# A change to a kernel

A Trainium2 kernel in Tile for eight cores. Each change is traced through the code before it is run; then its result is given, and at the end why.

## The inputs

From the reference program:

~~~python
kernel_name = 'mk_metaformer_d1_conv_nhwc512_r4_15d77f'
_drawn_inputs = setup_float32
def setup_float32(seed: int=0):
    np.random.seed(seed)
    _w = jnp.asarray
    def _rec_inputs():
        import jax
        import jax.numpy as jnp
        _gk = jax.random.key(0)
        x = -0.000125 + 0.9999 * jax.random.normal(jax.random.fold_in(_gk, 1), (16, 16, 16, 128), jnp.float32)
        return x
    x = _rec_inputs()
    def _L0_conv_setup():
        import jax, jax.numpy as jnp
        import numpy as np
        GROUPS = 8
        STRIDES = (1, 1)
        DILATION = (1, 1)
        key = jax.random.key(0)
        k1, k2, k3 = jax.random.split(key, 3)
        inputs = jax.random.normal(k1, (16, 16, 16, 128), dtype=jnp.float32)
        kernel = jax.random.normal(k2, (3, 3, 128 // GROUPS, 128), dtype=jnp.float32) * 0.05
        bias = jax.random.normal(k3, (128,), dtype=jnp.float32) * 0.05
        return {'inputs': inputs, 'kernel': kernel, 'bias': bias}
    _L0_conv_all = _L0_conv_setup()
    _L0_conv_in = {k: v for k, v in _L0_conv_all.items() if k in ('kernel', 'bias')}
    del _L0_conv_all
    def _L0_ffn_setup():
        import jax, jax.numpy as jnp
        import numpy as np
        B, S, D, H, E, K = (2, 512, 128, 256, 8, 2)
        def _moe(x, router_w, w_gate, w_up, w_down):
            bsz, seq, d = x.shape
            flat = x.reshape(-1, d)
            logits = flat @ router_w.T
            topk_vals, topk_idx = jax.lax.top_k(logits, K)
            topk_w = jax.nn.softmax(topk_vals, axis=-1)
            s = flat.shape[0]
            dense_w = jnp.zeros((s, E), dtype=flat.dtype).at[jnp.arange(s)[:, None], topk_idx].add(topk_w)
            g = jnp.einsum('sd,edh->esh', flat, w_gate)
            u = jnp.einsum('sd,edh->esh', flat, w_up)
            y = jnp.einsum('esh,ehd->esd', jax.nn.silu(g) * u, w_down)
            out = jnp.einsum('esd,se->sd', y, dense_w)
            return out.reshape(bsz, seq, d)
        key = jax.random.key(0)
        k1, k2, k3, k4, k5 = jax.random.split(key, 5)
        return {'x': jax.random.normal(k1, (B, S, D), dtype=jnp.float32), 'router_w': jax.random.normal(k2, (E, D), dtype=jnp.float32) * D ** (-0.5), 'w_gate': jax.random.normal(k3, (E, D, H), dtype=jnp.float32) * D ** (-0.5), 'w_up': jax.random.normal(k4, (E, D, H), dtype=jnp.float32) * D ** (-0.5), 'w_down': jax.random.normal(k5, (E, H, D), dtype=jnp.float32) * H ** (-0.5)}
    _L0_ffn_all = _L0_ffn_setup()
    _L0_ffn_in = {k: v for k, v in _L0_ffn_all.items() if k in ('router_w', 'w_gate', 'w_up', 'w_down')}
    del _L0_ffn_all
    return {'x': x, 'L0_conv_kernel': _L0_conv_in['kernel'], 'L0_conv_bias': _L0_conv_in['bias'], 'L0_ffn_router_w': _L0_ffn_in['router_w'], 'L0_ffn_w_gate': _L0_ffn_in['w_gate'], 'L0_ffn_w_up': _L0_ffn_in['w_up'], 'L0_ffn_w_down': _L0_ffn_in['w_down']}
def setup_float32(seed=0):
    import zlib
    import numpy as np
    out = dict(_drawn_inputs(seed))
    spreads = {}
    factors = {}
    for name, (base, spread) in spreads.items():
        noise = np.random.default_rng([zlib.crc32(name.encode()), seed]).standard_normal(out[name].shape)
        drawn = base * np.exp(spread * noise) if base else spread * noise
        out[name] = jnp.asarray(drawn.astype(out[name].dtype))
    for name, factor in factors.items():
        out[name] = (out[name] * factor).astype(out[name].dtype)
    return out
def setup_inputs():
    return {k: jnp.asarray(v).astype(jnp.bfloat16) for k, v in setup_float32(0).items()}
~~~

## The kernel

This version passes the check below.

~~~python
import concourse.bass as bass
from concourse import mybir
from concourse.libnrt import (
    PhysicalAddress,
    get_dma_mask_from_physical,
    logical_to_physical_core_id,
)
BF = mybir.dt.bfloat16
F32 = mybir.dt.float32
ACT = mybir.ActivationFunctionType
ALU = mybir.AluOpType
ENG = mybir.EngineType
NE = 8
NT = 4
NWARM = 5
def input_shard_spec():
    return {"x": (("core_a", "core_b", "hbm"), None, None, None)}
def kernel(tc, ins, outs):
    nc = tc.nc
    x, ck, cb = ins["x"], ins["L0_conv_kernel"], ins["L0_conv_bias"]
    rw, wg, wu, wd = (
        ins["L0_ffn_router_w"],
        ins["L0_ffn_w_gate"],
        ins["L0_ffn_w_up"],
        ins["L0_ffn_w_down"],
    )
    out = outs[0]
    with (
        tc.sbuf_pool(name="const", bufs=1) as const,
        tc.sbuf_pool(name="ffn", bufs=4) as ffn,
        tc.psum_pool(name="pm", bufs=2) as pm,
        tc.psum_pool(name="pg", bufs=2) as pg,
        tc.psum_pool(name="pu", bufs=2) as pu,
        tc.psum_pool(name="po", bufs=2) as po,
        tc.manual_schedule(engines={ENG.PE, ENG.DVE, ENG.Activation, ENG.Pool}),
    ):
        recv = const.tile([128, 8, NT, 128], BF, name="recv")
        res = const.tile([128, NT, 128], BF, name="res")
        kst = const.tile([128, 9, 128], BF, name="kst")
        warm = const.tile([128, 512], BF, name="warm")
        nc.vector.memset(warm[:], 0.0)
        xs = [const.tile([128, 2, 128], BF, name=f"xs{b}") for b in range(2)]
        xv = x.rearrange("b (t h) w c -> b (h w) t c", t=2)
        nc.sync.dma_start(out=xs[0][:, 0], in_=xv[0][:, 0])
        nc.scalar.dma_start(out=xs[0][:, 1], in_=xv[0][:, 1])
        nc.vector.memset(kst[:], 0.0)
        nc.scalar.dma_start(out=kst[0:16], in_=ck.rearrange("kh kw i o -> i (kh kw) o"))
        nc.sync.dma_start(out=xs[1][:], in_=xv[1])
        bias = const.tile([128, 128], BF, name="bias")
        nc.sync.dma_start(out=bias[:], in_=cb[:].partition_broadcast(128))
        rwT = const.tile([128, NE], BF, name="rwT")
        wgs = const.tile([128, NE, 256], BF, name="wgs")
        wus = const.tile([128, NE, 256], BF, name="wus")
        wds = const.tile([128, NE, 2, 128], BF, name="wds")
        wgv, wuv = wg.rearrange("e d h -> d e h"), wu.rearrange("e d h -> d e h")
        wdv = wd.rearrange("e (p c) d -> p e c d", c=2)
        nc.sync.dma_start(out=wgs[:, 0:2], in_=wgv[:, 0:2])
        with nc.allow_non_contiguous_dma("small transposed router load"):
            nc.sync.dma_start(out=rwT[:], in_=rw.rearrange("e d -> d e"))
        nc.sync.dma_start(out=wgs[:, 2:4], in_=wgv[:, 2:4])
        nc.sync.dma_start(out=wus[:, 0:4], in_=wuv[:, 0:4])
        nc.sync.dma_start(out=wds[:, 0:4], in_=wdv[:, 0:4])
        nc.sync.dma_start(out=wgs[:, 4:8], in_=wgv[:, 4:8])
        nc.sync.dma_start(out=wus[:, 4:8], in_=wuv[:, 4:8])
        nc.sync.dma_start(out=wds[:, 4:8], in_=wdv[:, 4:8])
        ident = const.tile([128, 128], BF, name="ident")
        avg = const.tile([128, 128], BF, name="avg")
        zsel = const.tile([128, 240], BF, name="zsel")
        shl = const.tile([128, 8, 16], BF, name="shl")
        shr = const.tile([128, 8, 16], BF, name="shr")
        xpad = [[const.tile([128, 288], BF, name=f"xpad{b}_{kw}") for kw in range(3)] for b in range(2)]
        eps1 = const.tile([128, 1], F32, name="eps1")
        eps2 = const.tile([128, 1], F32, name="eps2")
        scr = const.tile([128, 1], F32, name="scr")
        mhalf = const.tile([128, NT, 1], F32, name="mhalf")
        nc.vector.memset(eps1[:], 1e-6)
        nc.vector.memset(eps2[:], 1e-5)
        nc.vector.memset(mhalf[:], -0.5)
        nc.vector.memset(avg[:], 1.0 / 128)
        for b in range(2):
            for kw in range(3):
                nc.vector.memset(xpad[b][kw][:, 0:16], 0.0)
                nc.vector.memset(xpad[b][kw][:, 272:288], 0.0)
        nc.gpsimd.memset(zsel[:], 0.0)
        nc.gpsimd.affine_select(out=zsel[:], in_=zsel[:], compare_op=ALU.not_equal, fill=1.0,
                                base=112, pattern=[[-1, 240]], channel_multiplier=1)
        nc.gpsimd.memset(ident[:], 0.0)
        nc.gpsimd.affine_select(out=ident[:], in_=ident[:], compare_op=ALU.not_equal, fill=1.0,
                                base=0, pattern=[[-1, 128]], channel_multiplier=1)
        nc.gpsimd.memset(shl[:], 0.0)
        nc.gpsimd.memset(shr[:], 0.0)
        nc.gpsimd.affine_select(out=shl[:, :, 1:16], in_=shl[:, :, 1:16], compare_op=ALU.not_equal, fill=1.0,
                                base=0, pattern=[[-16, 8], [-1, 15]], channel_multiplier=1)
        nc.gpsimd.affine_select(out=shr[:, :, 0:15], in_=shr[:, :, 0:15], compare_op=ALU.not_equal, fill=1.0,
                                base=-1, pattern=[[-16, 8], [-1, 15]], channel_multiplier=1)
        perm = [shl[:].rearrange("p h w -> p (h w)"), ident[:], shr[:].rearrange("p h w -> p (h w)")]
        wps = pg.tile([128, 512], F32, name="wps", tag="pg")
        def warmup(n, cols=512):
            for _ in range(n):
                nc.tensor.matmul(wps[:, 0:cols], lhsT=warm[:, 0:128], rhs=warm[:, 0:cols], start=True, stop=True)
        kbd = const.tile([128, 9, 128], BF, name="kbd")
        def build_kernel():
            pools = [(po, "po"), (po, "po"), (pu, "pu")]
            for r, (pool, tag) in enumerate(pools):
                kps = pool.tile([128, 3, 128], F32, name=f"kps{r}", tag=tag)
                for g in range(8):
                    nc.tensor.matmul(kps[:, :, 16 * g : 16 * g + 16], lhsT=zsel[:, 112 - 16 * g : 240 - 16 * g],
                                     rhs=kst[:, 3 * r : 3 * r + 3, 16 * g : 16 * g + 16], start=True, stop=True)
                nc.scalar.copy(kbd[:, 3 * r : 3 * r + 3], kps[:])
        def small(name, n=1):
            return const.tile([128, n], F32, name=name)
        xh = [const.tile([128, 2, 128], BF, name=f"xh{b}") for b in range(2)]
        def ln1_stats(b):
            st = const.tile([128, 2, 6], F32, name=f"st1_{b}")
            mv = const.tile([128, 2, 2], F32, name=f"mv1_{b}")
            sd = const.tile([128, 2, 1], F32, name=f"sd1_{b}")
            for t in range(2):
                nc.vector.bn_stats(out=st[:, t], in_=xs[b][:, t])
            for t in range(2):
                nc.vector.bn_aggr(out=mv[:, t], in_=st[:, t])
            nc.scalar.activation(sd[:], mv[:, :, 1:2], ACT.Sqrt, bias=eps1[:])
            return mv, sd
        def ln1_norm(b, mv, sd, eng):
            rs = const.tile([128, 2, 1], F32, name=f"rs1_{b}")
            nc.vector.reciprocal(rs[:], sd[:])
            for t in range(2):
                eng.tensor_scalar(out=xh[b][:, t], in0=xs[b][:, t], scalar1=mv[:, t, 0:1],
                                        scalar2=rs[:, t, 0:1], op0=ALU.subtract, op1=ALU.mult)
        def transposes(b):
            pts = {kw: pool.tile([128, 256], BF, name=f"pt{kw}", tag=tag)
                   for kw, pool, tag in ((1, pm, "pm"), (0, pg, "pg"), (2, pu, "pu"))}
            for t in range(2):
                for kw in (1, 0, 2):
                    nc.tensor.transpose(pts[kw][:, 128 * t : 128 * t + 128], xh[b][:, t], perm[kw])
            return pts
        def xpad_copy(b, pts, kw, copy):
            copy(xpad[b][kw][:, 16:272], pts[kw][:])
        tt = [const.tile([128, 128], F32, name=f"tt{i}") for i in range(NT)]
        th = [const.tile([128, 128], BF, name=f"th{i}") for i in range(NT)]
        thT = [const.tile([128, 128], BF, name=f"thT{i}") for i in range(NT)]
        ths = [const.tile([128, NE, 128], BF, name=f"ths{i}") for i in range(NT)]
        wdg = [const.tile([128, NE, 128], BF, name=f"wdg{i}") for i in range(NT)]
        def conv(i, pool, tag):
            b, t = divmod(i, 2)
            cps = pool.tile([128, 128], F32, name="cps", tag=tag)
            nc.tensor.matmul(cps[:], lhsT=avg[:], rhs=bias[:], start=True, stop=False)
            ks = [(kh, kw) for kw in (1, 0, 2) for kh in range(3)]
            for kh, kw in ks:
                r0 = 8 * t + kh
                nc.tensor.matmul(cps[:], lhsT=xpad[b][kw][:, 16 * r0 : 16 * r0 + 128],
                                 rhs=kbd[:, 3 * kh + kw], start=False, stop=((kh, kw) == ks[-1]))
            return cps
        def residual(i, cps):
            b, t = divmod(i, 2)
            nc.vector.scalar_tensor_tensor(out=tt[i][:], in0=cps[:], scalar=0.0, in1=xs[b][:, t],
                                           op0=ALU.max, op1=ALU.add)
        mv2 = const.tile([128, NT, 2], F32, name="mv2")
        rs2 = const.tile([128, NT, 1], F32, name="rs2")
        def ln2_stats(i):
            st = small(f"st2_{i}", 6)
            nc.vector.bn_stats(out=st[:], in_=tt[i][:])
            return st
        def ln2_aggr(i, st):
            nc.vector.bn_aggr(out=mv2[:, i], in_=st[:])
        def ln2_sqrt(i):
            nc.scalar.activation(rs2[:, i], mv2[:, i, 1:2], ACT.Sqrt, bias=eps2[:])
        def ln2_pow(lo, hi):
            nc.gpsimd.tensor_scalar(out=rs2[:, lo:hi], in0=mv2[:, lo:hi, 1:2], scalar1=1e-5, scalar2=None, op0=ALU.add)
            nc.gpsimd.tensor_tensor(out=rs2[:, lo:hi], in0=rs2[:, lo:hi], in1=mhalf[:, lo:hi], op=ALU.pow)
        def ln2_norm(i, eng):
            eng.tensor_scalar(out=th[i][:], in0=tt[i][:], scalar1=mv2[:, i, 0:1],
                              scalar2=rs2[:, i, 0:1], op0=ALU.subtract, op1=ALU.mult)
        def tok_t(i, copy):
            pt2 = pm.tile([128, 128], BF, name="pt2", tag="pm")
            nc.tensor.transpose(pt2[:], th[i][:], ident[:])
            copy(thT[i][:], pt2[:])
        def logits(i):
            lg = pm.tile([128, NE], F32, name="lg", tag="pm")
            nc.tensor.matmul(lg[:], lhsT=thT[i][:], rhs=rwT[:], start=True, stop=True)
            return lg
        def route(i, lg):
            top, nsm, mk, tz = small(f"top{i}", 8), small(f"nsm{i}"), small(f"mk{i}", NE), small(f"tz{i}", NE)
            nc.vector.max(out=top[:], in_=lg[:])
            nc.vector.tensor_scalar(out=mk[:], in0=lg[:], scalar1=top[:, 1:2], scalar2=0.5,
                                    op0=ALU.is_ge, op1=ALU.mult)
            nc.vector.tensor_scalar(out=nsm[:], in0=top[:, 0:1], scalar1=top[:, 1:2], scalar2=-0.5,
                                    op0=ALU.add, op1=ALU.mult)
            nc.scalar.activation(tz[:], lg[:], ACT.Tanh, bias=nsm[:])
            return tz, mk
        def weights(i, tz, mk):
            w = const.tile([128, NE], BF, name=f"w{i}")
            nc.vector.scalar_tensor_tensor(out=w[:], in0=tz[:], scalar=1.0, in1=mk[:],
                                           op0=ALU.add, op1=ALU.mult)
            return w
        def diag(i, w, step):
            for e in range(0, NE, step):
                nc.gpsimd.affine_select(
                    out=wdg[i][:, e : e + step], in_=w[:, e : e + step].unsqueeze(2).broadcast_to([128, step, 128]),
                    compare_op=ALU.is_equal, fill=0.0, base=0, pattern=[[0, step], [-1, 128]], channel_multiplier=1)
        def scaled(i, e, n, copy):
            sp = pm.tile([128, 4, 128], F32, name="sp", tag="pm")
            for j in range(n):
                nc.tensor.matmul(sp[:, j], lhsT=th[i][:], rhs=wdg[i][:, e + j], start=True, stop=True)
            copy(ths[i][:, e : e + n], sp[:, 0:n])
        ysb = const.tile([128, NE, 128], BF, name="ysb")
        ops, gq, uq, hq, yq = {}, {}, {}, {}, {}
        def gate(s):
            i, p = divmod(s, 4)
            gps = pg.tile([128, 2, 2, 128], F32, name="gps", tag="pg")
            for j in range(2):
                for c in range(2):
                    nc.tensor.matmul(gps[:, j, c], lhsT=wgs[:, 2 * p + j, c::2], rhs=thT[i][:], start=True, stop=True)
            sg = ffn.tile([128, 2, 2, 128], BF, name="sg")
            nc.scalar.activation(sg[:], gps[:], ACT.Silu)
            gq[s] = sg
        def up(s):
            i, p = divmod(s, 4)
            ups = pu.tile([128, 2, 2, 128], F32, name="ups", tag="pu")
            for j in range(2):
                e = 2 * p + j
                rhs = ths[i][:, e] if i else thT[i][:]
                for c in range(2):
                    nc.tensor.matmul(ups[:, j, c], lhsT=wus[:, e, c::2], rhs=rhs, start=True, stop=True)
            uq[s] = ups
        def hid(s):
            h = ffn.tile([128, 2, 2, 128], BF, name="h")
            nc.vector.tensor_tensor(out=h[:], in0=gq.pop(s)[:], in1=uq.pop(s)[:], op=ALU.mult)
            hq[s] = h
        def down(s):
            i, p = divmod(s, 4)
            h = hq.pop(s)
            if i == 0:
                if p % 2 == 0:
                    yq[p // 2] = pm.tile([128, 4, 128], F32, name="yps", tag="pm")
                for j in range(2):
                    for c in range(2):
                        nc.tensor.matmul(yq[p // 2][:, 2 * (p % 2) + j], lhsT=h[:, j, c], rhs=wds[:, 2 * p + j, c],
                                         start=(c == 0), stop=(c == 1))
                if p % 2:
                    nc.scalar.copy(ysb[:, 2 * p - 2 : 2 * p + 2], yq[p // 2][:])
                return
            if p == 0:
                ops[i] = po.tile([128, 128], F32, name="ops", tag="po")
            for j in range(2):
                for c in range(2):
                    nc.tensor.matmul(ops[i][:], lhsT=h[:, j, c], rhs=wds[:, 2 * p + j, c],
                                     start=(p == 0 and j == 0 and c == 0), stop=(p == 3 and j == 1 and c == 1))
            if p == 3:
                nc.vector.tensor_tensor(out=res[:, i], in0=tt[i][:], in1=ops[i][:], op=ALU.add)
        def combine():
            ops[0] = po.tile([128, 128], F32, name="ops", tag="po")
            for e in range(NE):
                nc.tensor.matmul(ops[0][:], lhsT=wdg[0][:, e], rhs=ysb[:, e], start=(e == 0), stop=(e == NE - 1))
            nc.vector.tensor_tensor(out=res[:, 0], in0=tt[0][:], in1=ops[0][:], op=ALU.add)
        vcopy, acopy = nc.vector.tensor_copy, nc.scalar.copy
        ov = out.rearrange("(r b) (t h) w c -> (h w) r (b t) c", b=2, t=2)
        groups = [(0, 2), (2, 3), (3, 4)]
        def exchange(cc, q):
            lo, hi = groups[q]
            for arm in tc.SwitchCoreId([ENG.Pool, ENG.SP], n=128):
                rank = arm.logical % 8
                if rank == 0:
                    if q == 0:
                        cc.wait_entry_barrier(synchronizes=[recv[:]])
                    nc.sync.dma_start(out=ov[:, 0, lo:hi], in_=res[:, lo:hi])
                    inc = sum(
                        get_dma_mask_from_physical(
                            logical_to_physical_core_id(arm.logical + r), arm.pa.phys
                        ).bit_count()
                        for r in range(1, 8)
                    )
                    cc.wait_inc(cc.sems[q], inc, acquire=[recv[:, 1:8, lo:hi]])
                    for i in range(lo, hi):
                        nc.sync.dma_start(out=ov[:, 1:8, i], in_=recv[:, 1:8, i])
                else:
                    dst = PhysicalAddress.from_phys(
                        logical_to_physical_core_id(arm.logical - rank), node_id=arm.node_id_4
                    )
                    cc.remote_dma(
                        recv[:, rank, lo:hi], res[:, lo:hi], remote_sem=cc.sems[q],
                        pid=dst.pnc, routing_id=dst.rid,
                        dma_engine_mask=get_dma_mask_from_physical(arm.pa.phys, dst.phys),
                    )
        with tc.collective(replica_groups=[list(range(8))], shared_outs=[recv[:]], sems=3) as cc:
            warmup(NWARM)
            dve, pool = nc.vector, nc.gpsimd
            n0 = ln1_stats(0)
            build_kernel()
            ln1_norm(0, *n0, dve)
            warmup(2, 256)
            pt = transposes(0)
            n1 = ln1_stats(1)
            warmup(3, 128)
            xpad_copy(0, pt, 1, vcopy)
            xpad_copy(0, pt, 0, acopy)
            xpad_copy(0, pt, 2, vcopy)
            c0 = conv(0, pm, "pm")
            ln1_norm(1, *n1, dve)
            residual(0, c0)
            st0 = ln2_stats(0)
            pt = transposes(1)
            ln2_aggr(0, st0)
            c1 = conv(1, po, "po")
            xpad_copy(1, pt, 0, acopy)
            xpad_copy(1, pt, 1, vcopy)
            ln2_sqrt(0)
            nc.scalar.activation(scr[:], eps1[:], ACT.Silu)
            nc.vector.reciprocal(rs2[:, 0], rs2[:, 0])
            xpad_copy(1, pt, 2, vcopy)
            ln2_norm(0, dve)
            residual(1, c1)
            c2 = conv(2, po, "po")
            tok_t(0, vcopy)
            st1 = ln2_stats(1)
            gate(0)
            up(0)
            lg = logits(0)
            gate(1)
            ln2_aggr(1, st1)
            ln2_pow(1, 2)
            residual(2, c2)
            c3 = conv(3, po, "po")
            st2 = ln2_stats(2)
            rt = route(0, lg)
            ln2_aggr(2, st2)
            hid(0)
            up(1)
            residual(3, c3)
            ln2_norm(1, dve)
            st3 = ln2_stats(3)
            w0 = weights(0, *rt)
            diag(0, w0, 4)
            ln2_aggr(3, st3)
            ln2_pow(2, 4)
            hid(1)
            tok_t(1, vcopy)
            gate(2)
            up(2)
            lg = logits(1)
            down(0)
            rt = route(1, lg)
            hid(2)
            w1 = weights(1, *rt)
            diag(1, w1, 4)
            ln2_norm(2, pool)
            ln2_norm(3, pool)
            gate(3)
            up(3)
            down(1)
            hid(3)
            gate(4)
            down(2)
            scaled(1, 0, 4, acopy)
            nxt = {}
            def extra(s):
                if s == 4:
                    scaled(1, 4, 4, acopy)
                    combine()
                    tok_t(2, acopy)
                    nxt["lg2"] = logits(2)
                if s == 5:
                    rt = route(2, nxt["lg2"])
                    diag(2, weights(2, *rt), 4)
                if s == 6:
                    tok_t(3, acopy)
                    nxt["lg3"] = logits(3)
                if s == 7:
                    scaled(2, 0, 4, acopy)
                    rt = route(3, nxt["lg3"])
                    diag(3, weights(3, *rt), 4)
                if s == 8:
                    scaled(2, 4, 4, acopy)
                if s == 10:
                    scaled(3, 0, 4, acopy)
                    exchange(cc, 0)
                if s == 12:
                    scaled(3, 4, 4, acopy)
                if s == 14:
                    exchange(cc, 1)
            for s in range(4, 16):
                if s + 1 < 16:
                    gate(s + 1)
                up(s)
                hid(s)
                if s == 4:
                    down(3)
                elif s > 5:
                    down(s - 2)
                extra(s)
            down(14)
            down(15)
            exchange(cc, 2)
~~~

## The check

Each version is built for the chip and then run in the instruction-level simulator with its race detector on. The run must end, and the outputs must be finite and agree with the reference within bounds. A version can fail by a data race, a semaphore race, a deadlock, NaN or inf, wrong values, a read of memory that it has not written, or a refusal by the build. The simulator fills memory that was never written with NaN and refuses most reads of bytes that still belong to an earlier tile. Tile gives a tile its slot at its first write; tiles of one tag take their slots in the order in which the code first writes them, while other ready work may be reordered; a deadlock over slots is found when the kernel is built.

## Change 1, to the kernel above

~~~diff
--- before.py
+++ after.py
@@ -13,6 +13,7 @@
 NE = 8
 NT = 4
 NWARM = 5
+PRE = (3,)
 def input_shard_spec():
     return {"x": (("core_a", "core_b", "hbm"), None, None, None)}
 def kernel(tc, ins, outs):
@@ -38,14 +39,15 @@
         res = const.tile([128, NT, 128], BF, name="res")
         kst = const.tile([128, 9, 128], BF, name="kst")
         warm = const.tile([128, 512], BF, name="warm")
-        nc.vector.memset(warm[:], 0.0)
         xs = [const.tile([128, 2, 128], BF, name=f"xs{b}") for b in range(2)]
         xv = x.rearrange("b (t h) w c -> b (h w) t c", t=2)
+        nc.vector.memset(kst[:, 0:5], 0.0)
+        nc.gpsimd.memset(kst[:, 5:9], 0.0)
+        nc.vector.memset(warm[:], 0.0)
         nc.sync.dma_start(out=xs[0][:, 0], in_=xv[0][:, 0])
-        nc.scalar.dma_start(out=xs[0][:, 1], in_=xv[0][:, 1])
-        nc.vector.memset(kst[:], 0.0)
-        nc.scalar.dma_start(out=kst[0:16], in_=ck.rearrange("kh kw i o -> i (kh kw) o"))
-        nc.sync.dma_start(out=xs[1][:], in_=xv[1])
+        nc.sync.dma_start(out=xs[0][:, 1], in_=xv[0][:, 1])
+        nc.scalar.dma_start(out=xs[1][:], in_=xv[1])
+        nc.sync.dma_start(out=kst[0:16], in_=ck.rearrange("kh kw i o -> i (kh kw) o"))
         bias = const.tile([128, 128], BF, name="bias")
         nc.sync.dma_start(out=bias[:], in_=cb[:].partition_broadcast(128))
         rwT = const.tile([128, NE], BF, name="rwT")
@@ -202,7 +204,7 @@
             for j in range(n):
                 nc.tensor.matmul(sp[:, j], lhsT=th[i][:], rhs=wdg[i][:, e + j], start=True, stop=True)
             copy(ths[i][:, e : e + n], sp[:, 0:n])
-        ysb = const.tile([128, NE, 128], BF, name="ysb")
+        ysb = [const.tile([128, NE, 128], BF, name=f"ysb{i}") for i in range(2)]
         ops, gq, uq, hq, yq = {}, {}, {}, {}, {}
         def gate(s):
             i, p = divmod(s, 4)
@@ -218,7 +220,7 @@
             ups = pu.tile([128, 2, 2, 128], F32, name="ups", tag="pu")
             for j in range(2):
                 e = 2 * p + j
-                rhs = ths[i][:, e] if i else thT[i][:]
+                rhs = ths[i][:, e] if i in PRE else thT[i][:]
                 for c in range(2):
                     nc.tensor.matmul(ups[:, j, c], lhsT=wus[:, e, c::2], rhs=rhs, start=True, stop=True)
             uq[s] = ups
@@ -229,7 +231,7 @@
         def down(s):
             i, p = divmod(s, 4)
             h = hq.pop(s)
-            if i == 0:
+            if i not in PRE:
                 if p % 2 == 0:
                     yq[p // 2] = pm.tile([128, 4, 128], F32, name="yps", tag="pm")
                 for j in range(2):
@@ -237,7 +239,7 @@
                         nc.tensor.matmul(yq[p // 2][:, 2 * (p % 2) + j], lhsT=h[:, j, c], rhs=wds[:, 2 * p + j, c],
                                          start=(c == 0), stop=(c == 1))
                 if p % 2:
-                    nc.scalar.copy(ysb[:, 2 * p - 2 : 2 * p + 2], yq[p // 2][:])
+                    nc.scalar.copy(ysb[i % 2][:, 2 * p - 2 : 2 * p + 2], yq[p // 2][:])
                 return
             if p == 0:
                 ops[i] = po.tile([128, 128], F32, name="ops", tag="po")
@@ -247,11 +249,13 @@
                                      start=(p == 0 and j == 0 and c == 0), stop=(p == 3 and j == 1 and c == 1))
             if p == 3:
                 nc.vector.tensor_tensor(out=res[:, i], in0=tt[i][:], in1=ops[i][:], op=ALU.add)
-        def combine():
-            ops[0] = po.tile([128, 128], F32, name="ops", tag="po")
-            for e in range(NE):
-                nc.tensor.matmul(ops[0][:], lhsT=wdg[0][:, e], rhs=ysb[:, e], start=(e == 0), stop=(e == NE - 1))
-            nc.vector.tensor_tensor(out=res[:, 0], in0=tt[0][:], in1=ops[0][:], op=ALU.add)
+        def combine(i, lo, hi):
+            if lo == 0:
+                ops[i] = po.tile([128, 128], F32, name="ops", tag="po")
+            for e in range(lo, hi):
+                nc.tensor.matmul(ops[i][:], lhsT=wdg[i][:, e], rhs=ysb[i % 2][:, e], start=(e == 0), stop=(e == NE - 1))
+            if hi == NE:
+                nc.vector.tensor_tensor(out=res[:, i], in0=tt[i][:], in1=ops[i][:], op=ALU.add)
         vcopy, acopy = nc.vector.tensor_copy, nc.scalar.copy
         ov = out.rearrange("(r b) (t h) w c -> (h w) r (b t) c", b=2, t=2)
         groups = [(0, 2), (2, 3), (3, 4)]
@@ -311,82 +315,80 @@
             residual(1, c1)
             c2 = conv(2, po, "po")
             tok_t(0, vcopy)
+            gate(0)
             st1 = ln2_stats(1)
-            gate(0)
-            up(0)
-            lg = logits(0)
-            gate(1)
             ln2_aggr(1, st1)
             ln2_pow(1, 2)
             residual(2, c2)
-            c3 = conv(3, po, "po")
-            st2 = ln2_stats(2)
-            rt = route(0, lg)
-            ln2_aggr(2, st2)
-            hid(0)
-            up(1)
-            residual(3, c3)
-            ln2_norm(1, dve)
-            st3 = ln2_stats(3)
-            w0 = weights(0, *rt)
-            diag(0, w0, 4)
-            ln2_aggr(3, st3)
-            ln2_pow(2, 4)
-            hid(1)
-            tok_t(1, vcopy)
-            gate(2)
-            up(2)
-            lg = logits(1)
-            down(0)
-            rt = route(1, lg)
-            hid(2)
-            w1 = weights(1, *rt)
-            diag(1, w1, 4)
-            ln2_norm(2, pool)
-            ln2_norm(3, pool)
-            gate(3)
-            up(3)
-            down(1)
-            hid(3)
-            gate(4)
-            down(2)
-            scaled(1, 0, 4, acopy)
-            nxt = {}
-            def extra(s):
+            lgs, sts, rts = {}, {}, {}
+            def pe_extra(s):
+                if s == 0:
+                    lgs[0] = logits(0)
+                if s == 1:
+                    tok_t(1, acopy)
+                if s == 2:
+                    lgs[1] = logits(1)
                 if s == 4:
-                    scaled(1, 4, 4, acopy)
-                    combine()
                     tok_t(2, acopy)
-                    nxt["lg2"] = logits(2)
                 if s == 5:
-                    rt = route(2, nxt["lg2"])
-                    diag(2, weights(2, *rt), 4)
+                    lgs[2] = logits(2)
+                    combine(0, 0, 4)
                 if s == 6:
                     tok_t(3, acopy)
-                    nxt["lg3"] = logits(3)
+                    combine(0, 4, 8)
                 if s == 7:
-                    scaled(2, 0, 4, acopy)
-                    rt = route(3, nxt["lg3"])
-                    diag(3, weights(3, *rt), 4)
+                    lgs[3] = logits(3)
+                if s == 9:
+                    scaled(3, 0, 4, acopy)
+                    combine(1, 0, 4)
+                if s == 10:
+                    combine(1, 4, 8)
+                if s == 11:
+                    scaled(3, 4, 4, acopy)
+                    exchange(cc, 0)
+                if s == 13:
+                    combine(2, 0, 4)
+                if s == 14:
+                    combine(2, 4, 8)
+                if s == 15:
+                    exchange(cc, 1)
+            def dve_extra(s):
+                if s == 0:
+                    ln2_norm(1, dve)
+                    sts[2] = ln2_stats(2)
+                if s == 1:
+                    rts[0] = route(0, lgs[0])
+                    residual(3, c3)
+                    ln2_aggr(2, sts[2])
+                    sts[3] = ln2_stats(3)
+                if s == 2:
+                    diag(0, weights(0, *rts[0]), 4)
+                    ln2_aggr(3, sts[3])
+                    ln2_pow(2, 4)
+                    ln2_norm(2, pool)
+                    ln2_norm(3, pool)
+                if s == 3:
+                    rts[1] = route(1, lgs[1])
+                if s == 4:
+                    diag(1, weights(1, *rts[1]), 4)
+                if s == 6:
+                    rts[2] = route(2, lgs[2])
+                if s == 7:
+                    diag(2, weights(2, *rts[2]), 4)
+                    rts[3] = route(3, lgs[3])
                 if s == 8:
-                    scaled(2, 4, 4, acopy)
-                if s == 10:
-                    scaled(3, 0, 4, acopy)
-                    exchange(cc, 0)
-                if s == 12:
-                    scaled(3, 4, 4, acopy)
-                if s == 14:
-                    exchange(cc, 1)
-            for s in range(4, 16):
+                    diag(3, weights(3, *rts[3]), 4)
+            for s in range(16):
                 if s + 1 < 16:
                     gate(s + 1)
                 up(s)
+                if s == 0:
+                    c3 = conv(3, po, "po")
                 hid(s)
-                if s == 4:
-                    down(3)
-                elif s > 5:
+                if s >= 2:
                     down(s - 2)
-                extra(s)
+                pe_extra(s)
+                dve_extra(s)
             down(14)
             down(15)
             exchange(cc, 2)
~~~

### Trace

1. The hunks in order.
 - `PRE = (3,)` is a new constant.
 - Loads: `memset(kst)` is split over DVE (`0:5`) and Pool (`5:9`). The loads of `xs[0]`, `xs[1]` and `kst[0:16]` move between the sync and scalar queues.
 - `ysb` becomes two SBUF tiles of [128, 8, 128] bf16, one more 2 KiB per partition.
 - `up`: only token tile 3 uses `ths`. Tiles 0 to 2 use `thT`.
 - `down`: tiles 0, 1 and 2 now take the `yps` path (tag `pm`), copied into `ysb[i % 2]`.
 - `combine(i, lo, hi)` is split in halves. `ops[i]` has tag `po`.
 - The main schedule is a single loop over s = 0..15, with `pe_extra` and `dve_extra` called after `down(s - 2)`.

2. Are `kst` bytes all written before the read? The two memsets cover 0:5 and 5:9 on all 128 partitions, and the DMA then overwrites partitions 0:16. The DMA follows both memsets in code over the same tile, so Tile tracks that write-after-write and generates the semaphores. `build_kernel` reads afterwards. This closes. A Pool memset on SBUF is legal.

3. Algebra of the new path: y_e unweighted goes to `ysb`, then `combine` multiplies by `wdg[i][:, e]`, the diagonal of weights, as tile 0 did before. Values for i = 1, 2 are therefore the same sum in another order. `ysb[i % 2]` for i = 2 reuses `ysb[0]`. Its first write is the copy in `down(9)` at s = 11, after `combine(0, 4, 8)` in code at s = 6, so it is ordered by the tracked dependency. `ths[3]` comes from `scaled(3, 0, 4)` at s = 9 and `scaled(3, 4, 4)` at s = 11, before `up(12)` at s = 12. `wdg[3]` comes from `diag(3)` at s = 8. This closes.

4. Tag `po`, two banks: kps0, kps1, c1, c2, c3, ops0 (s = 5), ops1 (s = 9), ops2 (s = 13), ops3 (`down(12)`, s = 14). c3 needs c1's bank, freed by `residual(1, c1)` earlier. ops0 needs c2's bank, freed by `residual(2, c2)` before the loop. ops3 needs ops1's bank, freed by the add of `combine(1, 4, 8)` at s = 10. `combine(2, 4, 8)` comes after ops3's first write, but ops2 holds the other bank. No blockage.

5. Tag `pm`, two banks; the order of first writes must be followed, since `down` now puts long-lived `yps` there for tiles 1 and 2. The first trips:
 - Before the loop: pt2 of tile 0, freed by its `vcopy`.
 - s = 0: `lgs[0] = logits(0)`, held until `route(0, ...)` at s = 1.
 - s = 1: pt2 of tile 1, freed by `acopy`. Its input `th[1]` is written by `ln2_norm(1, dve)` at s = 0. Then route(0) reads lg0: `max` and `mk` on DVE, `Tanh` on Activation.
 - s = 2: `down(0)` opens yps(0,1), with route(0) already earlier on both engines. Then lg1 goes into the other bank, pt2 tile 1 being already copied.
 - s = 3: `down(1)` ends yps(0,1) and `nc.scalar.copy` frees it. `route(1)` frees lg1.
 No cycle up to here.

6. Middle trips:
 - s = 4: `down(2)` opens yps(2,3). `tok_t(2, acopy)` takes lg1's bank, and its copy frees it again.
 - s = 5: `down(3)` finishes yps(2,3), and it is copied. `lgs[2] = logits(2)` opens lg2. `combine(0, 0, 4)` uses `po`. `dve_extra(5)` has no branch, so lg2 is not read yet.
 - s = 6: `down(4)`: i = 1, p = 0, `1 not in PRE`, so `yq[0] = pm.tile(...)` opens yps(4,5). This tile stays live until the p = 1 copy in `down(5)` at s = 7. Both banks are now held: lg2 and yps(4,5).
 - s = 6, `pe_extra`: `tok_t(3, acopy)` opens a third `pm` tile, pt2 of tile 3.

7. Can pt2 of tile 3 get a bank? It needs lg2 or yps(4,5) released. yps(4,5) needs `down(5)` at s = 7, behind the transpose on PE. lg2 needs all of `route(2, lgs[2])`, called from `dve_extra(6)`, which stands after `pe_extra(6)`. Its Activation reader is `nc.scalar.activation(tz[:], lg[:], ACT.Tanh, bias=nsm[:])`. The Activation order at s = 6 is Silu of gate(7), then `copy(thT[3], pt2)`, then this Tanh. The copy waits for the transpose, the transpose waits for lg2's bank, and lg2 waits for the Tanh behind the copy.

8. Could DVE break it? DVE order at s = 6 is `hid(6)`, then the add of `combine(0, 4, 8)` (`hi == NE`), then route(2)'s `max` and `mk`. The add waits for combine matmuls that stand behind the blocked transpose on PE. So DVE closes a second cycle by itself.

9. Could the scheduler lift route(2) ahead? The kernel opens `tc.manual_schedule(engines={ENG.PE, ENG.DVE, ENG.Activation, ENG.Pool})`, which names the engines in both cycles, so their written order is taken as the order issued. The Trainium skill's PSUM page also gives ScalarE and VectorE queues as strict FIFO, and its TensorE page says that matmuls start and complete in program order. The internals of `manual_schedule` are not printed.

10. Did the earlier version avoid this? There tile 1's `down(4)` used `po`, and no `pm` tile stood beside lg2 when `tok_t(3)` opened. The third live tile is new.

11. Remaining places: s = 7 puts lg3 beside yps(4,5), and `route(3)` is in the same trip. At s = 8 `down(6)` opens the next yps after that route, and at s = 9 `scaled(3, 0, 4)` opens after `down(7)` and its copy. Those would run. `exchange(cc, 0)` at s = 11 follows both adds, at s = 6 and s = 10. `exchange(cc, 1)` at s = 15 follows `combine(2, 4, 8)`.

12. Weighing: the only fault found is the `pm` slot cycle at s = 6. It depends on no timing, and it should be met while the kernel is built, before any value is computed. The forecast is a deadlock over slots.

Verdict before the run: it deadlocks (chance of passing: 4 in 100).

### Result

The version deadlocked.

~~~text
concourse.bass_interp.DeadlockException: Deadlock detected!
Tile pt2_552 (needed by I-553, InstMatmult from kernel.py::177) is waiting for a slot of tag 'pm' of pool 'pm' (bufs=2); all of that tag's slots are held by lg_526, yps_547.
If the tiles on a line above must be live at the same time, raise bufs= for their tag or give some of them another tag.
Core 0, ins I-554, InstTensorCopy from kernel.py::178 deadlocked waiting for instruction I-553, InstMatmult from kernel.py::177 to complete in instruction I-554
Core 0, ins I-555, InstMatmult from kernel.py::256 deadlocked waiting for instruction I-553, InstMatmult from kernel.py::177 to start in instruction I-555
Core 0, ins I-556, InstMatmult from kernel.py::256 deadlocked waiting for instruction I-555, InstMatmult from kernel.py::256 to start in instruction I-556
Core 0, ins I-557, InstMatmult from kernel.py::256 deadlocked waiting for instruction I-556, InstMatmult from kernel.py::256 to start in instruction I-557
Core 0, ins I-559, InstTensorTensor from kernel.py::258 deadlocked waiting for instruction I-558, InstMatmult from kernel.py::256 to complete in instruction I-559
Core 0, ins I-564, InstMax from kernel.py::185 deadlocked waiting for instruction I-559, InstTensorTensor from kernel.py::258 to start in instruction I-564
Core 0, ins I-565, InstTensorScalarPtr from kernel.py::186 deadlocked waiting for instruction I-564, InstMax from kernel.py::185 to complete in instruction I-565
Core 0, ins I-566, InstTensorScalarPtr from kernel.py::188 deadlocked waiting for instruction I-564, InstMax from kernel.py::185 to complete in instruction I-566
Core 0, ins I-566, InstTensorScalarPtr from kernel.py::188 deadlocked waiting for instruction I-565, InstTensorScalarPtr from 
~~~

## Trying a fix

Steps 6 to 8 found this: pt2_552 is token tile 3's transpose, lg_526 is lg2, yps_547 is yps(4,5); I-554, I-559 and I-564 are the queued copy, add and max. Route 2 must be issued before trip 6, since its logits already exist in trip 5.

~~~diff
--- before.py
+++ after.py
@@ -372,5 +372,5 @@
                 if s == 4:
                     diag(1, weights(1, *rts[1]), 4)
-                if s == 6:
+                if s == 5:
                     rts[2] = route(2, lgs[2])
                 if s == 7:
~~~

Route 2 now precedes the trip 6 copy on Activation and the combine add on DVE, so lg2 frees its bank for pt2 of tile 3 while yps(4,5) holds the other. No tile or byte is added. The later pm tiles never number three at once. The remaining risk is a hidden fault past the build: values rounded through ysb for tiles 1 and 2, or a race in the exchanges; both follow forms that passed before. Chance of passing: 90 in 100.

The patched version passed the check.

The run confirms that issuing `route(2, lgs[2])` in trip 5 removes the slot deadlock, and that no second fault stood behind it in this check; the patched version was not run on a chip. The patch cures the fault. On DVE, `hid(6)` now stands behind route 2, and so behind its wait for `logits(2)`; the change otherwise stays whole. By the printed order, calling `tok_t(3, acopy)` in trip 7, ahead of `logits(3)`, would do too, untested. So the try's "must be issued before trip 6" is too strong.

## Why change 1 failed

When all slots of a tag are held, at least one holder's readers must be able to finish without waiting, directly or through an engine's written order, for the new request. The rule comes from the slot message and the code's order. Before the change two things protected these lines: `route(2, nxt["lg2"])` stood in `extra(5)`, ahead of the `tok_t(3, acopy)` of `extra(6)`, and tile 1's `down(4)` accumulated in `po`, so it took no `pm` slot.

On a chip. The build stops while the instructions are being ordered, so no program exists and nothing reaches a chip.

The trace in hindsight. The forecast was right, by the real cause; steps 6 to 8 decided it, and the message confirms the DVE ring of step 8.

Step 10 names only half of the earlier protection. Its "no `pm` tile stood beside lg2 when `tok_t(3)` opened" leaves out that lg2's readers in `extra(5)` were already written by then, so lg2 did not need its slot any longer either.

Step 9 rested on the unprinted inside of `manual_schedule`. The DVE `max` waiting for the combine add to start settles that DVE keeps the written order, and the patched version passed once the place of `route(2, lgs[2])` alone was changed. The ring through the Tanh in step 7 stays likely, since no printed line of the message shows it.

To carry over. When a change puts a tile that lives across loop trips into a shared PSUM tag, or moves a reader to a later trip, list the live tiles of that tag at each first write under the manual order. With all slots held, check that one holder's readers can all finish without waiting for the new request, either directly or through any engine's written order.
